# A change to a kernel

A Trainium2 kernel in raw Bass. Each change is traced through the code before it is run; then its result is given, and at the end why.

## The inputs

From the reference program:

~~~python
kernel_name = 'mk_macaron_d1_jaxref_r4_3e321f'
_drawn_inputs = setup_inputs
def setup_inputs(seed: int=0):
    np.random.seed(seed)
    _w = jnp.asarray
    def _L0_attn_setup():
        import jax, jax.numpy as jnp
        import numpy as np
        D_MODEL = 256
        N_HEADS = 16
        K_TOP = 64
        D_HEAD = D_MODEL // N_HEADS
        key = jax.random.key(seed)
        ks = jax.random.split(key, 9)
        B, L = (8, 1024)
        bound = 1.0 / np.sqrt(D_MODEL)
        lin = lambda k: jax.random.uniform(k, (D_MODEL, D_MODEL), jnp.float32, -bound, bound)
        vec = lambda k: jax.random.uniform(k, (D_MODEL,), jnp.float32, -bound, bound)
        return {'query': jax.random.normal(ks[0], (B, L, D_MODEL), jnp.float32), 'Wq': lin(ks[1]), 'bq': vec(ks[2]), 'Wk': lin(ks[3]), 'bk': vec(ks[4]), 'Wv': lin(ks[5]), 'bv': vec(ks[6]), 'Wo': lin(ks[7]), 'bo': vec(ks[8])}
    _L0_attn_in = _L0_attn_setup()
    def _L0_ffn_setup():
        import jax, jax.numpy as jnp
        import numpy as np
        B, S, H, E = (2, 2048, 256, 8)
        SCALE = 0.5
        key = jax.random.key(seed)
        k1, k2 = jax.random.split(key)
        x = jax.random.normal(k1, (B, S, H), dtype=jnp.float32)
        gate_w = jax.random.normal(k2, (E, H), dtype=jnp.float32) * 0.02
        coeff = SCALE * (1.0 + 0.05 * jnp.arange(E, dtype=jnp.float32))
        expert_w = coeff[:, None, None] * jnp.eye(H, dtype=jnp.float32)
        return {'x': x, 'gate_w': gate_w, 'expert_w': expert_w}
    _L0_ffn_in = _L0_ffn_setup()
    _d = {'L0_attn_query': _L0_attn_in['query'], 'L0_attn_Wq': _L0_attn_in['Wq'], 'L0_attn_bq': _L0_attn_in['bq'], 'L0_attn_Wk': _L0_attn_in['Wk'], 'L0_attn_bk': _L0_attn_in['bk'], 'L0_attn_Wv': _L0_attn_in['Wv'], 'L0_attn_bv': _L0_attn_in['bv'], 'L0_attn_Wo': _L0_attn_in['Wo'], 'L0_attn_bo': _L0_attn_in['bo'], 'L0_ffn_gate_w': _L0_ffn_in['gate_w'], 'L0_ffn_expert_w': _L0_ffn_in['expert_w']}
    _x0 = _d['L0_attn_query']
    _d['L0_attn_query'] = jax.random.normal(jax.random.fold_in(jax.random.key(seed), 1), (16, 1024, 256), dtype=_x0.dtype)
    del _x0
    return _d
def setup_inputs(seed=0):
    import zlib
    import numpy as np
    out = dict(_drawn_inputs(seed))
    spreads = {}
    factors = {'L0_attn_Wq': 5.775,
     'L0_attn_bq': 7.62,
     'L0_attn_Wk': 8.0,
     'L0_attn_bk': 8.0,
     'L0_attn_Wv': 8.0,
     'L0_attn_bv': 7.388,
     'L0_attn_Wo': 4.629,
     'L0_attn_bo': 2.874}
    for name, (base, spread) in spreads.items():
        noise = np.random.default_rng([zlib.crc32(name.encode()), seed]).standard_normal(out[name].shape)
        drawn = base * np.exp(spread * noise) if base else spread * noise
        out[name] = jnp.asarray(drawn.astype(out[name].dtype))
    for name, factor in factors.items():
        out[name] = (out[name] * factor).astype(out[name].dtype)
    return out
~~~

## The kernel

This version passes the check below. Parts that the changes do not touch are left out, as marked.

~~~python
import numpy as np
import concourse.bass as bass
from concourse import mybir
from contextlib import ExitStack
F32 = mybir.dt.float32
ALU = mybir.AluOpType
ACT = mybir.ActivationFunctionType
AX = mybir.AxisListType
P = 128
B, L, D = 16, 1024, 256
H = 16
DH = D // H
NF = L // 2 + 1
KTOP = 64
E = 8
KB = D // P
NJ = 4
HL = L // 2
# ... lines 19 to 24 stand in the diff
    fwd = np.zeros((P, 2, NJ, 512))
    for h in range(2):
        for j in range(NJ):
            t = (512 * h + 4 * p + j)[:, None]
            if j % 2 == 0:
# ... lines 30 to 35 left out
    cinv = np.zeros((P, 2, 2, 512))
    sinv = np.zeros((P, 2, 2, 512))
# ... lines 38 to 42 left out
            sinv[:, par, qt] = wt * np.sin(w * ((f * t) % L))
    cnyq = (np.where(t % 2 == 0, 1.0, -1.0) / L)[None, :]
    head = (np.arange(KB)[None, :] * P + p[:, None]) // DH
    ind = (head[:, :, None] == np.arange(H)).astype(np.float64)
    indt = ind.transpose(2, 1, 0)
# ... lines 48 to 55 stand in the diff
        def _(sp):
            for s in sems:
                sp.sem_inc(s, 1)
class Chain:
    def __init__(self, eng, sem, before):
        self.eng, self.sem, self.before, self.k = eng, sem, before, 0
    def link(self, ins):
        self.k += 1
        ins.then_inc(self.sem, 1)
        self.eng.wait_ge(self.sem, self.before + self.k + 1)
    def link_hold(self, ins, turn):
        self.k += 1
        ins.then_inc(self.sem, 1)
        self.eng.wait_ge(self.sem, self.before + self.k + 1)
        self.eng.sem_inc(turn, 1)
def layer_norm_stats(nc, ch, turn, stats, mv, x3, n):
    for r in range(n):
        ins = nc.vector.bn_stats(stats[:, r, :], x3[:, r, :])
    ch.link_hold(ins, turn)
    for r in range(n):
        ins = nc.vector.bn_aggr(mv[:, r, :], stats[:, r, :])
    ch.link(ins)
def rsqrt_refine(nc, ch, var, root, r0, tmp):
    ch.link(nc.vector.reciprocal(r0, root))
    ch.link(nc.vector.tensor_tensor(tmp, r0, r0, ALU.mult))
    ch.link(nc.vector.tensor_tensor(tmp, tmp, var, ALU.mult))
    ch.link(nc.vector.tensor_scalar(tmp, tmp, -0.5, 1.5, ALU.mult, ALU.add))
    ch.link(nc.vector.tensor_tensor(r0, r0, tmp, ALU.mult))
LN_STEPS = 2 + 1 + 5
def setup_weights(nc, w, args, cst):
# ... lines 86 to 91 stand in the diff
        evacuated = ctx.enter_context(nc.semaphore("setup_evacuated"))
        scaled = ctx.enter_context(nc.semaphore("setup_scaled"))
        start_at_one(nc, [loaded, transposed, evacuated, scaled])
# ... lines 95 to 101 stand in the diff
        for i, k in enumerate(("bq", "bk", "bv")):
            loads.append((w["bias"][:, i, :], args["L0_attn_" + k].rearrange("(k p) -> p k", p=P)))
        loads.append((w["bo"][0:1, :], args["L0_attn_bo"].rearrange("(a d) -> a d", a=1)))
        total = 16 * len(loads)
        groups = E * KB
        @block.sync
        def _(sp):
            with nc.allow_non_contiguous_dma(reason="three bias vectors, once"):
                for dst, src in loads:
                    sp.dma_start(dst, src).then_inc(loaded, 16)
# ... lines 112 to 117 stand in the diff
                    pe.wait_ge(evacuated, g - 1 + 1)
                for fb in range(KB):
                    ins = nc.tensor.transpose(pt[g % 2][:, fb * P:(fb + 1) * P], raw[:, e, fb, k * P:(k + 1) * P],
                                              w["ident"][:, :])
# ... lines 122 to 128 left out
        def _(act):
            for g in range(groups):
                e, k = g // KB, g % KB
                act.wait_ge(transposed, g + 1 + 1)
                nc.scalar.copy(w["expert"][:, k, e * D:(e + 1) * D], pt[g % 2][:, 0:D]).then_inc(evacuated, 1)
            act.wait_ge(transposed, groups + 1 + 1)
            nc.scalar.copy(w["gate"][:, :], pt[0][:, 0:KB * E]).then_inc(evacuated, 1)
            act.wait_ge(evacuated, groups + 1 + 1)
        @block.vector
        def _(dve):
# ... lines 139 to 284 stand in the diff
        sems = []
        sem = lambda name: sems.append(ctx.enter_context(nc.semaphore(f"sp_{name}"))) or sems[-1]
        x = [sb(f"x{u}", [P, 2 * NJ, D]) for u in range(2)]
        n = [sb(f"n{u}", [P, 2 * NJ, D]) for u in range(2)]
        stats = sb("stats", [P, 2 * NJ, 6])
        mv = sb("mv", [P, 2 * NJ, 2])
        var, root, rstd, tmp = (sb(k, [P, 2 * NJ]) for k in ("var", "root", "rstd", "tmp"))
        even = sb("even", [P, KB, 512])
        X = sb("X", [P, KB, 2 * L // 2])
# ... lines 294 to 300 left out
        x_in = [sem(f"x_in{u}") for u in range(2)]
        es_out = [sem(f"es_out{u}") for u in range(2)]
        names = ("var_ready root_ready n_ready dft_ready even_ready X_ready proj_ready q_ready v_ready k_used "
                 "nyq_ready nyq_used sq_ready mag_in mag_ready qk_ready sums_ready es_ready ln_step dve_step pool_step").split()
        S = {k: sem(k) for k in names}
        turn = sem("turn")
        start_at_one(nc, sems)
        block = ctx.enter_context(nc.Block())
        PAIRS = B // 2
        seq = src.rearrange("(b h p j) c -> b p h (j c)", b=B, h=2, j=NJ)
        c0 = 4 * KB
        @block.sync
        def _(sp):
            def load(i, u):
                sp.dma_start(x[u][:, :, :].rearrange("p (h j) c -> p h (j c)", h=2),
                             seq[bass.ds(2 * i + u, 1), :, :, :].rearrange("a p h c -> (a p) h c")).then_inc(x_in[u], 16)
            def store(i, u):
                b = 2 * i + u
                sp.wait_ge(S["es_ready"], 4 * (b + 1) + 1)
                sp.sem_inc(turn, 1)
                sp.dma_start(es[bass.ds(b * H, H), :], esb[u][:, :]).then_inc(es_out[u], 16)
            for u in range(2):
                load(0, u)
            with sp.Fori(0, PAIRS - 1) as i:
                for u in range(2):
                    sp.wait_ge(S["n_ready"], 2 * i + u + 1 + 1)
# ... lines 327 to 335 left out
        def _(dve):
            def normalise(i, b, u):
                dve.wait_ge(x_in[u], 16 * (i + 1) + 1)
                ch = Chain(dve, S["ln_step"], b * LN_STEPS)
                layer_norm_stats(nc, ch, turn, stats, mv, x[u], 2 * NJ)
                ch.link(nc.vector.tensor_scalar(var[:, :], mv[:, :, 1], EPS, None, ALU.add))
                dve.sem_inc(S["var_ready"], 1)
                dve.wait_ge(S["root_ready"], b + 1 + 1)
                rsqrt_refine(nc, ch, var[:, :], root[:, :], rstd[:, :], tmp[:, :])
                for r in range(2 * NJ):
                    ins = nc.vector.tensor_scalar(n[u][:, r, :], x[u][:, r, :], mv[:, r, 0:1], rstd[:, r:r + 1],
                                                  ALU.subtract, ALU.mult)
                ins.then_inc(S["n_ready"], 1)
# ... lines 349 to 361 left out
            def scores(b):
                for m in range(KB):
# ... lines 364 to 369 left out
                    ch = Chain(dve, S["dve_step"], (KB * b + m))
# ... lines 371 to 389 left out
        def _(act):
# ... lines 391 to 444 left out
        def _(pool):
            def squares(b):
                for m in range(KB):
                    if m == 0:
                        pool.wait_ge(S["mag_ready"], KB * b + 1)
                    pool.wait_ge(S["q_ready"], KB * b + m + 1 + 1)
                    nc.gpsimd.tensor_tensor(sq[:, m, :], q[:, m, :], q[:, m, :], ALU.mult).then_inc(S["sq_ready"], 1)
                    pool.wait_ge(S["sq_ready"], KB * b + m + 1 + 1)
                    nc.gpsimd.tensor_tensor(sq[:, m, 1:512], sq[:, m, 1:512], sq[:, m, 513:1024],
                                            ALU.add).then_inc(S["mag_in"], 1)
            with pool.Fori(0, B) as b:
                squares(b)
# ... lines 457 to 501 left out
                        ins = nc.tensor.matmul(out, w["ind"][:, m * H:(m + 1) * H], val[:, m, lo:lo + n_],
                                               start=(m == 0), stop=(m == KB - 1))
# ... lines 504 to 515 left out
def selection_stage(nc, es, attn, outside):
    with ExitStack() as ctx:
        sb = lambda name, shape: ctx.enter_context(nc.sbuf_tensor(f"sel_{name}", shape, F32))
        sems = []
        sem = lambda name: sems.append(ctx.enter_context(nc.semaphore(f"sel_{name}"))) or sems[-1]
        G = B * H // P
        row = [sb(f"row{g}", [P, 2 * NF]) for g in range(G)]
# ... lines 523 to 525 left out
        col = [sb(f"col{g}", [P, 4]) for g in range(G)]
        row_in = [sem(f"row_in{g}") for g in range(G)]
        step, max_ready, exp_ready, out_ready, stored = (sem(k) for k in ("step", "max_ready", "exp_ready", "out_ready", "stored"))
        turn = sem("turn")
        start_at_one(nc, sems)
        block = ctx.enter_context(nc.Block())
        @block.sync
        def _(sp):
            for g in range(G):
                sp.dma_start(row[g][:, :], es[g * P:(g + 1) * P, :]).then_inc(row_in[g], 16)
            for g in range(G):
                sp.wait_ge(out_ready, g + 1 + 1)
                sp.sem_inc(turn, 1)
                sp.dma_start(attn[g * P:(g + 1) * P, :], prob[g][:, :]).then_inc(stored, 16)
                sp.dma_start(outside[g * P:(g + 1) * P, :], outs[g][:, :]).then_inc(stored, 16)
            sp.wait_ge(stored, 32 * G + 1)
            sp.sem_inc(turn, 1)
# ... lines 543 to 564 left out
        def _(act):
            for g in range(G):
                act.wait_ge(max_ready, g + 1 + 1)
                nc.scalar.activation(prob[g][:, :], row[g][:, NF:2 * NF], ACT.Exp, bias=col[g][:, 1:2],
                                     scale=1.0 / DH ** 0.5, accum_out=col[g][:, 2:3]).then_inc(exp_ready, 1)
def synthesis_stage(nc, w, src, attn, outside, means, vspec, dst):
    with ExitStack() as ctx:
        sb = lambda name, shape: ctx.enter_context(nc.sbuf_tensor(f"sy_{name}", shape, F32))
        sems = []
        sem = lambda name: sems.append(ctx.enter_context(nc.semaphore(f"sy_{name}"))) or sems[-1]
        GS = 4
        R = GS * H
        G = B // GS
        x = [sb(f"x{u}", [P, 2, NJ * D]) for u in range(2)]
        at = [sb(f"at{u}", [H, NF]) for u in range(2)]
# ... lines 580 to 591 left out
        py = [ctx.enter_context(nc.psum_tensor(f"sy_py{i}", [P, 512], F32)) for i in range(2)]
        po = [ctx.enter_context(nc.psum_tensor(f"sy_po{i}", [P, 512], F32)) for i in range(4)]
        x_in = [sem(f"x_in{u}") for u in range(2)]
# ... lines 595 to 599 left out
        turn = sem("turn")
        start_at_one(nc, sems)
        block = ctx.enter_context(nc.Block())
        seq = src.rearrange("(b h p j) c -> b p h (j c)", b=B, h=2, j=NJ)
        oseq = dst.rearrange("(b h p j) c -> b p h (j c)", b=B, h=2, j=NJ)
        one = lambda ap, b: ap[bass.ds(b, 1), :, :, :].rearrange("a p h c -> (a p) h c")
# ... lines 606 to 629 left out
        def _(dve):
            def group(g):
# ... lines 632 to 634 left out
                for c in range(2):
                    for m in range(KB):
                        ins = nc.vector.tensor_tensor(
# ... lines 638 to 643 left out
                    ins = nc.vector.tensor_scalar(zb[:, s, :], z[:, :], w["rowsel"][:, s:s + 1], None, ALU.mult)
                ins.then_inc(S["zb_ready"], 1)
            def attend(g, b, s):
# ... lines 647 to 651 left out
                for m in range(KB):
                    ins = nc.vector.tensor_tensor(av[:, m, 512:513], py[0][:, m:m + 1],
# ... lines 654 to 661 left out
                dve.sem_inc(S["y_ready"], 1)
            def residual(g, b, s):
                u = s % 2
                dve.wait_ge(x_in[u], 16 * (2 * g + s // 2 + 1) + 1)
                ch = Chain(dve, S["acc_step"], 4 * b)
                for jj in range(2):
                    cols = slice(jj * 512, (jj + 1) * 512)
                    x0, x1 = x[u][:, 0, cols], x[u][:, 1, cols]
# ... lines 670 to 692 left out
        def _(act):
# ... lines 694 to 720 left out
        def _(pe):
# ... lines 722 to 748 left out
                            ins = nc.tensor.matmul(py[par][0:R, :], outT_nyq[:, :], w["cnyq"][:, :],
                                                   start=False, stop=True)
# ... lines 751 to 759 left out
                    nc.tensor.matmul(pa[m][:, :], w["indt"][:, m * P:(m + 1) * P], at[u][:, 0:512],
                                     start=True, stop=True).then_inc(S["spread_ready"], 1)
                for m in range(KB):
                    ins = nc.tensor.matmul(py[0][:, m:m + 1], w["indt"][:, m * P:(m + 1) * P], at[u][:, 512:513],
                                           start=True, stop=True)
# ... lines 765 to 781 left out
            def inverse(g, b, s):
                pe.wait_ge(S["y_ready"], b + 1 + 1)
# ... lines 784 to 792 left out
                                nc.tensor.matmul(out, w["cinv"][:, i * 512 + j * P:i * 512 + (j + 1) * P],
                                                 y[:, yt, :], start=(qt == 0), stop=False)
# ... lines 795 to 808 left out
def build(nc, args, cst, out):
    x1 = nc.dram_tensor("x1", (B * L, D), F32, kind="Internal").ap()
    x2 = nc.dram_tensor("x2", (B * L, D), F32, kind="Internal").ap()
    es = nc.dram_tensor("energy_score", (B * H, 2 * NF), F32, kind="Internal").ap()
    attn = nc.dram_tensor("attn", (B * H, NF), F32, kind="Internal").ap()
    outside = nc.dram_tensor("outside", (B * H, NF), F32, kind="Internal").ap()
    query = args["L0_attn_query"].rearrange("b l d -> (b l) d")
    out = out.rearrange("b l d -> (b l) d")
# ... lines 817 to 823 stand in the diff
        w["bo"] = ctx.enter_context(nc.sbuf_tensor("w_bo", [1, D], F32))
# ... lines 825 to 838 stand in the diff
    import concourse.bacc as bacc
    from concourse.bass_utils import run_bass_kernel_spmd
    nc = bacc.Bacc("TRN2", target_bir_lowering=False, num_devices=1)
    arrays, args, cst = {}, {}, {}
    for name in _INS:
        a = np.ascontiguousarray(inputs[name])
        arrays[name + "_dram"] = a
# ... lines 846 to 852 stand in the diff
    return r.results[0]["out_dram"]
~~~

## The check

Each version is built for the chip and then run in the instruction-level simulator with its race detector on. The run must end, and the outputs must be finite and agree with the reference within bounds. A version can fail by a data race, a semaphore race, a deadlock, NaN or inf, wrong values, a read of memory that it has not written, or a refusal by the build. The simulator fills memory that was never written with NaN and refuses most reads of bytes that still belong to an earlier tile.

## Change 1, to the kernel above

~~~diff
--- before.py
+++ after.py
@@ -19,6 +19,11 @@
 EPS = 1e-5
 NEG = -3.0e38
 TILES = B * L // P
+SLOTS = TILES + E
+BIG = 2000000
+F16 = mybir.dt.float16
+I32 = mybir.dt.int32
+U32 = mybir.dt.uint32
 def constants():
     p = np.arange(P)
     w = 2 * np.pi / L
@@ -48,8 +53,13 @@
     rowsel = ((p[:, None] % 64) // 16 == np.arange(4)).astype(np.float64)
     c = {"fwd": fwd.reshape(P, -1), "cinv": cinv.reshape(P, -1), "sinv": sinv.reshape(P, -1), "cnyq": cnyq,
          "ind": ind.reshape(P, -1), "indt": np.ascontiguousarray(indt).reshape(H, -1), "rowsel": rowsel,
-         "ident": np.eye(P), "rank": np.broadcast_to(E - np.arange(E), (P, E))}
-    return {k: np.ascontiguousarray(v, dtype=np.float32) for k, v in c.items()}
+         "ident": np.eye(P), "rank": np.broadcast_to(E - np.arange(E), (P, E)),
+         "low": 4 * p[:, None] + np.arange(NJ) + 1, "high": np.broadcast_to(np.arange(2 * B), (P, 2 * B))}
+    half = {"before": p[:, None] < p[None, :], "ones": np.ones((P, P)),
+            "iota": np.broadcast_to(np.arange(SLOTS), (P, SLOTS))}
+    c = {k: np.ascontiguousarray(v, dtype=np.float32) for k, v in c.items()}
+    c.update({k: np.ascontiguousarray(v, dtype=np.float16) for k, v in half.items()})
+    return c
 def start_at_one(nc, sems):
     with nc.Block() as block:
         @block.sync
@@ -86,6 +96,7 @@
     with ExitStack() as ctx:
         raw = ctx.enter_context(nc.sbuf_tensor("raw_experts", [P, E, KB, D], F32))
         graw = ctx.enter_context(nc.sbuf_tensor("raw_gate", [E, D], F32))
+        gmean = ctx.enter_context(nc.sbuf_tensor("gate_mean", [E, 1], F32))
         pt = [ctx.enter_context(nc.psum_tensor(f"setup_ps{i}", [P, 512], F32)) for i in range(2)]
         loaded = ctx.enter_context(nc.semaphore("setup_loaded"))
         transposed = ctx.enter_context(nc.semaphore("setup_transposed"))
@@ -95,7 +106,8 @@
         block = ctx.enter_context(nc.Block())
         loads = [(raw[:, :, :, :], args["L0_ffn_expert_w"].rearrange("e (k p) h -> p e k h", p=P)),
                  (graw[:, :], args["L0_ffn_gate_w"])]
-        for k in ("fwd", "cinv", "sinv", "cnyq", "ind", "indt", "rowsel", "ident", "rank"):
+        for k in ("fwd", "cinv", "sinv", "cnyq", "ind", "indt", "rowsel", "ident", "rank", "low", "high", "before",
+                  "ones", "iota"):
             loads.append((w[k][:, :], cst[k]))
         for k in ("Wq", "Wk", "Wv", "Wo"):
             loads.append((w[k][:, :, :], args["L0_attn_" + k].rearrange("(k p) n -> p k n", p=P)))
@@ -112,6 +124,7 @@
         @block.tensor
         def _(pe):
             pe.wait_ge(loaded, total + 1)
+            pe.wait_ge(scaled, 4 + 1)
             for g in range(groups):
                 e, k = g // KB, g % KB
                 if g >= 2:
@@ -139,146 +152,385 @@
             dve.wait_ge(loaded, total + 1)
             nc.vector.tensor_scalar(w["bias"][:, :, :], w["bias"][:, :, :], float(L), None, ALU.mult).then_inc(scaled, 1)
             nc.vector.tensor_scalar(w["bo"][:, :], w["bo"][:, :], float(L), None, ALU.mult).then_inc(scaled, 1)
-            dve.wait_ge(scaled, 2 + 1)
-def expert_stage(nc, tag, w, src, dst):
+            nc.vector.reduce_sum(gmean[:, :], graw[:, :], AX.X).then_inc(scaled, 1)
+            dve.wait_ge(scaled, 3 + 1)
+            nc.vector.scalar_tensor_tensor(out=graw[:, :], in0=gmean[:, 0:1].broadcast_to([E, D]), scalar=-1.0 / D,
+                                           in1=graw[:, :], op0=ALU.mult, op1=ALU.add).then_inc(scaled, 1)
+            dve.wait_ge(scaled, 4 + 1)
+def score_stage(nc, tag, w, src, chosen):
     with ExitStack() as ctx:
         sb = lambda name, shape: ctx.enter_context(nc.sbuf_tensor(f"{tag}_{name}", shape, F32))
         sems = []
         sem = lambda name: sems.append(ctx.enter_context(nc.semaphore(f"{tag}_{name}"))) or sems[-1]
-        x = [sb(f"x{u}", [P, D]) for u in range(2)]
-        n = [sb(f"n{u}", [P, D]) for u in range(2)]
-        nT = [sb(f"nT{u}", [P, D]) for u in range(2)]
-        y = [sb(f"y{u}", [P, D]) for u in range(2)]
-        stats = [sb(f"stats{u}", [P, 1, 6]) for u in range(2)]
-        mv = [sb(f"mv{u}", [P, 1, 2]) for u in range(2)]
-        small = [sb(f"small{u}", [P, 4]) for u in range(2)]
-        pick = [sb(f"pick{u}", [P, 2, E]) for u in range(2)]
-        psE = [ctx.enter_context(nc.psum_tensor(f"{tag}_psE{g}", [P, 512], F32)) for g in range(4)]
-        psT = [ctx.enter_context(nc.psum_tensor(f"{tag}_psT{u}", [P, 512], F32)) for u in range(2)]
+        NX = 4
+        R = 2 * NJ // 2
+        x = [sb(f"x{u}", [P, 2 * NJ, D]) for u in range(NX)]
+        xT = [sb(f"xT{r}", [P, 2, KB, P]) for r in range(R)]
+        best, code = sb("best", [P, 2 * NJ]), sb("code", [P, 2 * NJ])
+        hit = sb("hit", [P, 2 * NJ, E])
+        psT = [ctx.enter_context(nc.psum_tensor(f"{tag}_psT{r}", [P, 512], F32)) for r in range(R)]
         psS = [ctx.enter_context(nc.psum_tensor(f"{tag}_psS{u}", [P, 512], F32)) for u in range(2)]
-        x_in = [sem(f"x_in{u}") for u in range(2)]
-        y_out = [sem(f"y_out{u}") for u in range(2)]
-        var_ready, root_ready, n_ready = sem("var_ready"), sem("root_ready"), sem("n_ready")
-        nT_in_psum, nT_ready = sem("nT_in_psum"), sem("nT_ready")
-        scores_ready, experts_ready, bank_used = sem("scores_ready"), sem("experts_ready"), sem("bank_used")
-        y_ready, ln_step, pick_step = sem("y_ready"), sem("ln_step"), sem("pick_step")
-        turn = sem("turn")
+        x_in = [sem(f"x_in{u}") for u in range(NX)]
+        xT_in_psum, xT_ready, scores_ready, chosen_ready, step, turn = (
+            sem(k) for k in ("xT_in_psum", "xT_ready", "scores_ready", "chosen_ready", "step", "turn"))
         start_at_one(nc, sems)
         block = ctx.enter_context(nc.Block())
-        PAIRS = TILES // 2
-        PICK_STEPS = 1 + 4 + E
-        rows = lambda ap, t: ap[bass.ds(t * P, P), :]
+        seq = src.rearrange("(b h p j) c -> b p h (j c)", b=B, h=2, j=NJ)
         @block.sync
         def _(sp):
             def load(i, u):
-                sp.dma_start(x[u][:, :], rows(src, 2 * i + u)).then_inc(x_in[u], 16)
-            def store(i, u):
-                sp.wait_ge(y_ready, 2 * i + u + 1 + 1)
-                sp.sem_inc(turn, 1)
-                sp.dma_start(rows(dst, 2 * i + u), y[u][:, :]).then_inc(y_out[u], 16)
-            for u in range(2):
+                sp.dma_start(x[u][:, :, :].rearrange("p (h j) c -> p h (j c)", h=2),
+                             seq[bass.ds(NX * i + u, 1), :, :, :].rearrange("a p h c -> (a p) h c")).then_inc(x_in[u], 16)
+            for u in range(NX):
                 load(0, u)
-            with sp.Fori(0, PAIRS - 1) as i:
-                for u in range(2):
-                    store(i, u)
+            with sp.Fori(0, B // NX - 1) as i:
+                for u in range(NX):
+                    sp.wait_ge(xT_in_psum, R * (NX * i + u + 1) + 1)
+                    sp.sem_inc(turn, 1)
                     load(i + 1, u)
-            for u in range(2):
-                store(PAIRS - 1, u)
-            for u in range(2):
-                sp.wait_ge(y_out[u], 16 * PAIRS + 1)
-                sp.sem_inc(turn, 1)
+        @block.tensor
+        def _(pe):
+            def transpose(b, u, r):
+                for c in range(2):
+                    for k in range(KB):
+                        ins = nc.tensor.transpose(psT[r][:, (2 * c + k) * P:(2 * c + k + 1) * P],
+                                                  x[u][:, 2 * r + c, k * P:(k + 1) * P], w["ident"][:, :])
+                ins.then_inc(xT_in_psum, 1)
+            def scores(b, u, r):
+                pe.wait_ge(xT_ready, R * b + r + 1 + 1)
+                for c in range(2):
+                    at = (2 * r + c) * E
+                    for k in range(KB):
+                        ins = nc.tensor.matmul(psS[u % 2][:, at:at + E], xT[r][:, c, k, :],
+                                               w["gate"][:, k * E:(k + 1) * E], start=(k == 0), stop=(k == KB - 1))
+                if r == R - 1:
+                    ins.then_inc(scores_ready, 1)
+            pe.sem_inc(chosen_ready, 2)
+            with pe.Fori(0, B // NX) as i:
+                for u in range(NX):
+                    b = NX * i + u
+                    pe.wait_ge(x_in[u], 16 * (i + 1) + 1)
+                    transpose(b, u, 0)
+                    transpose(b, u, 1)
+                    pe.wait_ge(chosen_ready, b + 1 + 1)
+                    scores(b, u, 0)
+                    for r in range(2, R):
+                        transpose(b, u, r)
+                        scores(b, u, r - 1)
+                    scores(b, u, R - 1)
         @block.scalar
         def _(act):
-            def root(t, u):
-                act.wait_ge(var_ready, t + 1 + 1)
-                nc.scalar.activation(small[u][:, 1:2], small[u][:, 0:1], ACT.Sqrt).then_inc(root_ready, 1)
-            def evacuate(t, u):
-                act.wait_ge(nT_in_psum, t + 1 + 1)
-                nc.scalar.copy(nT[u][:, :], psT[u][:, 0:D]).then_inc(nT_ready, 1)
-            root(0, 0)
-            evacuate(0, 0)
-            with act.Fori(0, PAIRS - 1) as i:
-                for u in range(2):
-                    root(2 * i + u + 1, 1 - u)
-                    evacuate(2 * i + u + 1, 1 - u)
-            root(TILES - 1, 1)
-            evacuate(TILES - 1, 1)
+            with act.Fori(0, B) as b:
+                for r in range(R):
+                    act.wait_ge(xT_in_psum, R * b + r + 1 + 1)
+                    nc.scalar.copy(xT[r][:, :, :, :].rearrange("p a k q -> p (a k q)"),
+                                   psT[r][:, :]).then_inc(xT_ready, 1)
         @block.vector
         def _(dve):
-            def normalise(i, t, u):
-                dve.wait_ge(x_in[u], 16 * (i + 1) + 1)
-                ch = Chain(dve, ln_step, t * LN_STEPS)
-                layer_norm_stats(nc, ch, turn, stats[u], mv[u], x[u][:, :].rearrange("p (a d) -> p a d", a=1), 1)
-                ch.link(nc.vector.tensor_scalar(small[u][:, 0:1], mv[u][:, 0, 1:2], EPS, None, ALU.add))
-                dve.sem_inc(var_ready, 1)
-                dve.wait_ge(root_ready, t + 1 + 1)
-                rsqrt_refine(nc, ch, small[u][:, 0:1], small[u][:, 1:2], small[u][:, 2:3], small[u][:, 3:4])
-                nc.vector.tensor_scalar(n[u][:, :], x[u][:, :], mv[u][:, 0, 0:1], small[u][:, 2:3],
-                                        ALU.subtract, ALU.mult).then_inc(n_ready, 1)
-            def choose(i, t, u):
-                ch = Chain(dve, pick_step, t * PICK_STEPS)
-                dve.wait_ge(n_ready, t + 1 + 1)
-                dve.wait_ge(y_out[u], 16 * i + 1)
-                ch.link(nc.vector.scalar_tensor_tensor(out=y[u][:, :], in0=n[u][:, :], scalar=0.5, in1=x[u][:, :],
-                                                       op0=ALU.mult, op1=ALU.add))
-                dve.wait_ge(scores_ready, t + 1 + 1)
-                m, one = pick[u][:, 0, :], pick[u][:, 1, :]
-                ch.link(nc.vector.reduce_max(small[u][:, 0:1], psS[u][:, 0:E], AX.X))
-                ch.link(nc.vector.scalar_tensor_tensor(out=m, in0=psS[u][:, 0:E], scalar=small[u][:, 0:1],
-                                                       in1=w["rank"][:, :], op0=ALU.is_equal, op1=ALU.mult))
-                ch.link(nc.vector.reduce_max(small[u][:, 1:2], m, AX.X))
-                ch.link(nc.vector.tensor_scalar(one, w["rank"][:, :], small[u][:, 1:2], 0.5,
-                                                ALU.is_equal, ALU.mult))
-                for e in range(E):
-                    g = e // 2
-                    if e % 2 == 0:
-                        dve.wait_ge(experts_ready, 4 * t + g + 1 + 1)
-                    ins = nc.vector.scalar_tensor_tensor(out=y[u][:, :], in0=psE[g][:, (e % 2) * D:(e % 2 + 1) * D],
-                                                         scalar=one[:, e:e + 1], in1=y[u][:, :],
-                                                         op0=ALU.mult, op1=ALU.add)
-                    ch.link(ins)
-                    if e % 2 == 1:
-                        dve.sem_inc(bank_used, 1)
-                dve.sem_inc(y_ready, 1)
-            normalise(0, 0, 0)
-            with dve.Fori(0, PAIRS - 1) as i:
-                normalise(i, 2 * i + 1, 1)
-                choose(i, 2 * i, 0)
-                normalise(i + 1, 2 * i + 2, 0)
-                choose(i, 2 * i + 1, 1)
-            normalise(PAIRS - 1, TILES - 1, 1)
-            choose(PAIRS - 1, TILES - 2, 0)
-            choose(PAIRS - 1, TILES - 1, 1)
+            with dve.Fori(0, B // 2) as i:
+                for u in range(2):
+                    b = 2 * i + u
+                    ch = Chain(dve, step, 5 * b)
+                    dve.wait_ge(scores_ready, b + 1 + 1)
+                    sc = psS[u][:, 0:2 * NJ * E].rearrange("p (t e) -> p t e", e=E)
+                    rank = w["rank"][:, :].unsqueeze(1).broadcast_to([P, 2 * NJ, E])
+                    wide = [P, 2 * NJ, E]
+                    ch.link(nc.vector.reduce_max(best[:, :], sc, AX.X))
+                    ch.link(nc.vector.tensor_tensor(hit[:, :, :], sc, best[:, :].unsqueeze(2).broadcast_to(wide),
+                                                    ALU.is_equal))
+                    ch.link(nc.vector.tensor_tensor(hit[:, :, :], hit[:, :, :], rank, ALU.mult))
+                    ch.link(nc.vector.reduce_max(code[:, :], hit[:, :, :], AX.X))
+                    ch.link(nc.vector.tensor_scalar(code[:, :], code[:, :], 1.0, None, ALU.max))
+                    nc.vector.tensor_tensor(chosen[:, bass.ds(b * 2 * NJ * E, 2 * NJ * E)].rearrange("p (t e) -> p t e", e=E),
+                                            rank, code[:, :].unsqueeze(2).broadcast_to(wide),
+                                            ALU.is_equal).then_inc(chosen_ready, 1)
+            dve.wait_ge(chosen_ready, B + 2 + 1)
+def routing_stage(nc, tag, w, chosen, index, expert_at):
+    with ExitStack() as ctx:
+        sb = lambda name, shape, dt=F32: ctx.enter_context(nc.sbuf_tensor(f"{tag}_{name}", shape, dt))
+        sems = []
+        sem = lambda name: sems.append(ctx.enter_context(nc.semaphore(f"{tag}_{name}"))) or sems[-1]
+        T = TILES
+        count = [sb(f"count{i}", [P, E, T]) for i in range(2)]
+        first = sb("first", [P, E, T])
+        where = sb("where", [P, T, E])
+        slot, tile_of, row_of = sb("slot", [P, T]), sb("tile_of", [P, T]), sb("row_of", [P, T])
+        ints = sb("ints", [P, T], I32)
+        ints2 = sb("ints2", [P, T], I32)
+        pad_i = sb("pad_i", [P, E], I32)
+        padded = sb("padded", [P, E])
+        ends = [sb(f"ends{i}", [P, E]) for i in range(2)]
+        base = sb("base", [P, E])
+        at_row = [sb(f"at_row{j}", [P, P], F16) for j in range(NJ)]
+        at_tile = [sb(f"at_tile{j}", [P, 2, SLOTS], F16) for j in range(NJ)]
+        low, empty = sb("low", [P, SLOTS]), sb("empty", [P, SLOTS])
+        past = sb("past", [1, SLOTS, E])
+        past_sum = sb("past_sum", [1, SLOTS])
+        ps_rank = ctx.enter_context(nc.psum_tensor(f"{tag}_rank", [P, T * E], F32))
+        ps_tot = ctx.enter_context(nc.psum_tensor(f"{tag}_tot", [P, T * E], F32))
+        ps_index = ctx.enter_context(nc.psum_tensor(f"{tag}_index", [P, 2 * SLOTS], F32))
+        counted, step, placed, used, hot = (sem(k) for k in ("counted", "step", "placed", "used", "hot"))
+        start_at_one(nc, sems)
+        block = ctx.enter_context(nc.Block())
+        QS = TILES // NJ
         @block.tensor
         def _(pe):
-            def transpose(t, u):
-                pe.wait_ge(n_ready, t + 1 + 1)
-                for k in range(KB):
-                    ins = nc.tensor.transpose(psT[u][:, k * P:(k + 1) * P], n[u][:, k * P:(k + 1) * P],
-                                              w["ident"][:, :])
+            for tab, out in (("before", ps_rank), ("ones", ps_tot)):
+                for c in range(0, T * E, 512):
+                    ins = nc.tensor.matmul(out[:, c:c + 512], w[tab][:, :], chosen[:, c:c + 512], start=True, stop=True)
+            ins.then_inc(counted, 1)
+            def place(q, first_, last_):
+                for j in range(NJ):
+                    pe.wait_ge(hot, NJ * q + j + 1 + 1)
+                    nc.tensor.matmul(ps_index[:, :], at_row[j][:, :], at_tile[j][:, :, :].rearrange("p a s -> p (a s)"),
+                                     start=(first_ and j == 0), stop=(last_ and j == NJ - 1)).then_inc(used, 1)
+            place(0, True, False)
+            with pe.Fori(1, QS - 1) as q:
+                place(q, False, False)
+            place(QS - 1, False, True)
+        @block.vector
+        def _(dve):
+            ch = Chain(dve, step, 0)
+            V = nc.vector
+            dve.wait_ge(counted, 1 + 1)
+            tot = ps_tot[:, :].rearrange("p (t e) -> p e t", e=E)
+            ch.link(V.tensor_copy(count[0][:, :, :], tot))
+            src, dst = count
+            d = 1
+            while d < T:
+                V.tensor_copy(dst[:, :, 0:d], src[:, :, 0:d])
+                ch.link(V.tensor_tensor(dst[:, :, d:T], src[:, :, d:T], src[:, :, 0:T - d], ALU.add))
+                src, dst, d = dst, src, 2 * d
+            ch.link(V.tensor_scalar(pad_i[:, :], src[:, :, T - 1], float(P - 1), None, ALU.add))
+            ch.link(V.tensor_scalar(pad_i[:, :], pad_i[:, :], 7, 7, ALU.logical_shift_right, ALU.logical_shift_left))
+            ch.link(V.tensor_copy(padded[:, :], pad_i[:, :]))
+            ch.link(V.tensor_copy(ends[0][:, :], padded[:, :]))
+            esrc, edst = ends
+            d = 1
+            while d < E:
+                V.tensor_copy(edst[:, 0:d], esrc[:, 0:d])
+                ch.link(V.tensor_tensor(edst[:, d:E], esrc[:, d:E], esrc[:, 0:E - d], ALU.add))
+                esrc, edst, d = edst, esrc, 2 * d
+            ch.link(V.tensor_tensor(base[:, :], esrc[:, :], padded[:, :], ALU.subtract))
+            ch.link(V.tensor_tensor(first[:, :, :], src[:, :, :], tot, ALU.subtract))
+            ch.link(V.tensor_tensor(first[:, :, :], first[:, :, :],
+                                    base[:, :].unsqueeze(2).broadcast_to([P, E, T]), ALU.add))
+            ch.link(V.tensor_tensor(where[:, :, :], ps_rank[:, :].rearrange("p (t e) -> p t e", e=E),
+                                    first[:, :, :].rearrange("p e t -> p t e"), ALU.add))
+            ch.link(V.tensor_tensor(where[:, :, :], where[:, :, :], chosen[:, :].rearrange("p (t e) -> p t e", e=E),
+                                    ALU.mult))
+            ch.link(V.reduce_sum(slot[:, :], where[:, :, :], AX.X))
+            ch.link(V.tensor_copy(ints[:, :], slot[:, :]))
+            ch.link(V.tensor_scalar(ints2[:, :], ints[:, :], 7, None, ALU.logical_shift_right))
+            V.tensor_copy(tile_of[:, :], ints2[:, :])
+            ch.link(V.tensor_scalar(ints[:, :], ints[:, :], P - 1, None, ALU.bitwise_and))
+            ch.link(V.tensor_copy(row_of[:, :], ints[:, :]))
+            ch.link(V.tensor_scalar(base[:, :], esrc[:, :], 1.0 / P, None, ALU.mult))
+            ch.link(V.tensor_tensor(past[:, :, :], w["iota"][0:1, :].unsqueeze(2).broadcast_to([1, SLOTS, E]),
+                                    base[0:1, :].unsqueeze(1).broadcast_to([1, SLOTS, E]), ALU.is_ge))
+            ch.link(V.reduce_sum(past_sum[:, :], past[:, :, :], AX.X))
+            ch.link(V.tensor_scalar(expert_at[:, :], past_sum[:, :], float(E - 1), float(D), ALU.min, ALU.mult))
+            def one_hots(q):
+                for j in range(NJ):
+                    t = NJ * q + j
+                    if not (isinstance(q, int) and q == 0):
+                        dve.wait_ge(used, NJ * (q - 1) + j + 1 + 1)
+                    row, tile = row_of[:, bass.ds(t, 1)], tile_of[:, bass.ds(t, 1)]
+                    V.tensor_scalar(at_row[j][:, :], w["iota"][:, 0:P], row, None, ALU.is_equal)
+                    V.tensor_scalar(at_tile[j][:, 0, :], w["iota"][:, :], tile, w["low"][:, j:j + 1],
+                                    ALU.is_equal, ALU.mult)
+                    V.tensor_scalar(at_tile[j][:, 1, :], w["iota"][:, :], tile, w["high"][:, bass.ds(q, 1)],
+                                    ALU.is_equal, ALU.mult).then_inc(hot, 1)
+            one_hots(0)
+            with dve.Fori(1, QS) as q:
+                one_hots(q)
+            dve.wait_ge(used, TILES + 1)
+            ch.link(V.tensor_copy(low[:, :], ps_index[:, 0:SLOTS]))
+            V.tensor_scalar(empty[:, :], low[:, :], 0.0, float(BIG), ALU.is_equal, ALU.mult)
+            ch.link(V.scalar_tensor_tensor(out=low[:, :], in0=ps_index[:, SLOTS:2 * SLOTS], scalar=512.0,
+                                           in1=low[:, :], op0=ALU.mult, op1=ALU.add))
+            ch.link(V.scalar_tensor_tensor(out=index[:, :], in0=low[:, :], scalar=-1.0, in1=empty[:, :],
+                                           op0=ALU.add, op1=ALU.add))
+def expert_stage(nc, tag, w, index, expert_at, src, dst):
+    with ExitStack() as ctx:
+        sb = lambda name, shape, dt=F32: ctx.enter_context(nc.sbuf_tensor(f"{tag}_{name}", shape, dt))
+        sems = []
+        sem = lambda name: sems.append(ctx.enter_context(nc.semaphore(f"{tag}_{name}"))) or sems[-1]
+        NB, AHEAD = 8, 6
+        ROUNDS = SLOTS // NB
+        x = [sb(f"x{k}", [P, D]) for k in range(NB)]
+        y = [sb(f"y{k}", [P, D]) for k in range(NB)]
+        n = [sb(f"n{k}", [P, 2, D]) for k in range(2)]
+        nT = [sb(f"nT{k}", [P, 2, KB, P]) for k in range(2)]
+        gather_at = [sb(f"gather_at{k}", [P, 1], I32) for k in range(NB)]
+        scatter_at = [sb(f"scatter_at{k}", [P, 1], I32) for k in range(NB)]
+        stats, mv = sb("stats", [P, 2, 6]), sb("mv", [P, 2, 2])
+        var, root, rstd, tmp = (sb(k, [P, 2]) for k in ("var", "root", "rstd", "tmp"))
+        psT = [ctx.enter_context(nc.psum_tensor(f"{tag}_psT{k}", [P, 512], F32)) for k in range(2)]
+        psY = [ctx.enter_context(nc.psum_tensor(f"{tag}_psY{k}", [P, 512], F32)) for k in range(4)]
+        gathered = [ctx.enter_context(nc.semaphore(f"{tag}_gathered{k}")) for k in range(NB)]
+        scattered = [ctx.enter_context(nc.semaphore(f"{tag}_scattered{k}")) for k in range(NB)]
+        cleared, gather_at_ready, scatter_at_ready, var_ready, root_ready, n_ready = (
+            sem(k) for k in ("cleared", "gather_at_ready", "scatter_at_ready", "var_ready", "root_ready", "n_ready"))
+        nT_in_psum, nT_ready, product_ready, y_ready, ln_step, y_step, turn = (
+            sem(k) for k in ("nT_in_psum", "nT_ready", "product_ready", "y_ready", "ln_step", "y_step", "turn"))
+        start_at_one(nc, sems)
+        block = ctx.enter_context(nc.Block())
+        first = lambda i: isinstance(i, int) and i == 0
+        last = lambda i: isinstance(i, int) and i == ROUNDS - 1
+        @block.gpsimd
+        def _(pool):
+            def gather(i, k):
+                pool.wait_ge(gather_at_ready, NB * i + k + 1 + 1)
+                pool.sem_inc(turn, 1)
+                pool.indirect_dma_start(out=x[k][:, :], out_offset=None, in_=src,
+                                        in_offset=bass.IndirectOffsetOnAxis(ap=gather_at[k][:, 0:1], axis=0),
+                                        bounds_check=B * L - 1, oob_is_err=False).then_inc(gathered[k], 16)
+            def scatter(i, k):
+                pool.wait_ge(y_ready, NB * i + k + 1 + 1)
+                pool.sem_inc(turn, 1)
+                pool.wait_ge(scatter_at_ready, NB * i + k + 1 + 1)
+                pool.sem_inc(turn, 1)
+                pool.indirect_dma_start(out=dst, out_offset=bass.IndirectOffsetOnAxis(ap=scatter_at[k][:, 0:1], axis=0),
+                                        in_=y[k][:, :], in_offset=None,
+                                        bounds_check=B * L - 1, oob_is_err=False).then_inc(scattered[k], 16)
+            def round_(i):
+                for k in range(NB):
+                    a = k + AHEAD
+                    if a < NB:
+                        gather(i, a)
+                    elif not last(i):
+                        gather(i + 1, a - NB)
+                    scatter(i, k)
+            pool.wait_ge(cleared, 1 + 1)
+            for k in range(AHEAD):
+                gather(0, k)
+            with pool.Fori(0, ROUNDS - 1) as i:
+                round_(i)
+            round_(ROUNDS - 1)
+            for k in range(NB):
+                pool.wait_ge(scattered[k], 16 * ROUNDS)
+        @block.scalar
+        def _(act):
+            def place_gather(i, k):
+                if not first(i):
+                    act.wait_ge(gathered[k], 16 * i)
+                    act.sem_inc(turn, 1)
+                nc.scalar.copy(gather_at[k][:, :], index[:, bass.ds(NB * i + k, 1)]).then_inc(gather_at_ready, 1)
+            def place_scatter(i, k):
+                if not first(i):
+                    act.wait_ge(scattered[k], 16 * i)
+                    act.sem_inc(turn, 1)
+                nc.scalar.copy(scatter_at[k][:, :], index[:, bass.ds(NB * i + k, 1)]).then_inc(scatter_at_ready, 1)
+            def pair(i, g):
+                at = NB // 2 * i + g
+                act.wait_ge(var_ready, at + 1 + 1)
+                nc.scalar.activation(root[:, :], var[:, :], ACT.Sqrt).then_inc(root_ready, 1)
+                act.wait_ge(nT_in_psum, at + 1 + 1)
+                nc.scalar.copy(nT[g % 2][:, :, :, :].rearrange("p a k q -> p (a k q)"),
+                               psT[g % 2][:, :]).then_inc(nT_ready, 1)
+            def round_(i):
+                for g in range(NB // 2):
+                    for k in (2 * g, 2 * g + 1):
+                        a = k + AHEAD
+                        if a < NB:
+                            place_gather(i, a)
+                        elif not last(i):
+                            place_gather(i + 1, a - NB)
+                        place_scatter(i, k)
+                    pair(i, g)
+            for k in range(AHEAD):
+                place_gather(0, k)
+            round_(0)
+            with act.Fori(1, ROUNDS - 1) as i:
+                round_(i)
+            round_(ROUNDS - 1)
+        @block.vector
+        def _(dve):
+            def normalise(i, g):
+                at = NB // 2 * i + g
+                ch = Chain(dve, ln_step, LN_STEPS * at)
+                for c in range(2):
+                    dve.wait_ge(gathered[2 * g + c], 16 * (i + 1))
+                    ins = nc.vector.bn_stats(stats[:, c, :], x[2 * g + c][:, :])
+                ch.link_hold(ins, turn)
+                for c in range(2):
+                    ins = nc.vector.bn_aggr(mv[:, c, :], stats[:, c, :])
+                ch.link(ins)
+                ch.link(nc.vector.tensor_scalar(var[:, :], mv[:, :, 1], EPS, None, ALU.add))
+                dve.sem_inc(var_ready, 1)
+                dve.wait_ge(root_ready, at + 1 + 1)
+                rsqrt_refine(nc, ch, var[:, :], root[:, :], rstd[:, :], tmp[:, :])
+                for c in range(2):
+                    ins = nc.vector.tensor_scalar(n[g % 2][:, c, :], x[2 * g + c][:, :], mv[:, c, 0:1],
+                                                  rstd[:, c:c + 1], ALU.subtract, ALU.mult)
+                ins.then_inc(n_ready, 1)
+            def finish(i, g):
+                for c in range(2):
+                    k = 2 * g + c
+                    s = NB * i + k
+                    ch = Chain(dve, y_step, s)
+                    dve.wait_ge(product_ready, s + 1 + 1)
+                    if not first(i):
+                        dve.wait_ge(scattered[k], 16 * i)
+                    ch.link(nc.vector.tensor_tensor(y[k][:, :], psY[k % 4][:, 0:D], n[g % 2][:, c, :], ALU.add))
+                    nc.vector.scalar_tensor_tensor(out=y[k][:, :], in0=y[k][:, :], scalar=0.5, in1=x[k][:, :],
+                                                   op0=ALU.mult, op1=ALU.add).then_inc(y_ready, 1)
+            def round_(i):
+                for g in range(NB // 2):
+                    if g + 1 < NB // 2:
+                        normalise(i, g + 1)
+                    elif not last(i):
+                        normalise(i + 1, 0)
+                    finish(i, g)
+            for k in range(NB):
+                ins = nc.vector.memset(x[k][:, :], 0.0)
+            ins.then_inc(cleared, 1)
+            normalise(0, 0)
+            round_(0)
+            with dve.Fori(1, ROUNDS - 1) as i:
+                round_(i)
+            round_(ROUNDS - 1)
+        @block.tensor
+        def _(pe):
+            def transpose(i, g):
+                pe.wait_ge(n_ready, NB // 2 * i + g + 1 + 1)
+                for c in range(2):
+                    for k in range(KB):
+                        ins = nc.tensor.transpose(psT[g % 2][:, (2 * c + k) * P:(2 * c + k + 1) * P],
+                                                  n[g % 2][:, c, k * P:(k + 1) * P], w["ident"][:, :])
                 ins.then_inc(nT_in_psum, 1)
-            def products(t, u):
-                pe.wait_ge(nT_ready, t + 1 + 1)
-                for k in range(KB):
-                    ins = nc.tensor.matmul(psS[u][:, 0:E], nT[u][:, k * P:(k + 1) * P],
-                                           w["gate"][:, k * E:(k + 1) * E], start=(k == 0), stop=(k == KB - 1))
-                ins.then_inc(scores_ready, 1)
-                for g in range(4):
-                    pe.wait_ge(bank_used, 4 * t + g + 1 + 1)
+            def product(i, g):
+                pe.wait_ge(nT_ready, NB // 2 * i + g + 1 + 1)
+                if not (first(i) and g < 2):
+                    pe.wait_ge(y_ready, NB * i + 2 * g - 2 + 1)
+                for c in range(2):
+                    s = NB * i + 2 * g + c
+                    col = pe.value_load(expert_at[0:1, bass.ds(s, 1)], min_val=0, max_val=(E - 1) * D)
                     for k in range(KB):
-                        ins = nc.tensor.matmul(psE[g][:, :], nT[u][:, k * P:(k + 1) * P],
-                                               w["expert"][:, k, g * 512:(g + 1) * 512],
-                                               start=(k == 0), stop=(k == KB - 1))
-                    ins.then_inc(experts_ready, 1)
-            pe.sem_inc(bank_used, 4)
+                        ins = nc.tensor.matmul(psY[(2 * g + c) % 4][:, 0:D], nT[g % 2][:, c, k, :],
+                                               w["expert"][:, k, bass.ds(col, D)], start=(k == 0), stop=(k == KB - 1))
+                    ins.then_inc(product_ready, 1)
+            def round_(i):
+                for g in range(NB // 2):
+                    if g + 1 < NB // 2:
+                        transpose(i, g + 1)
+                    elif not last(i):
+                        transpose(i + 1, 0)
+                    product(i, g)
             transpose(0, 0)
-            with pe.Fori(0, PAIRS - 1) as i:
-                for u in range(2):
-                    transpose(2 * i + u + 1, 1 - u)
-                    products(2 * i + u, u)
-            transpose(TILES - 1, 1)
-            products(TILES - 2, 0)
-            products(TILES - 1, 1)
+            round_(0)
+            with pe.Fori(1, ROUNDS - 1) as i:
+                round_(i)
+            round_(ROUNDS - 1)
+def routed_experts(nc, tag, w, src, dst):
+    with ExitStack() as ctx:
+        index = ctx.enter_context(nc.sbuf_tensor(f"{tag}_index_of_slots", [P, SLOTS], I32))
+        expert_at = ctx.enter_context(nc.sbuf_tensor(f"{tag}_expert_of_tile", [1, SLOTS], I32))
+        chosen = ctx.enter_context(nc.sbuf_tensor(f"{tag}_chosen", [P, TILES * E], F16))
+        score_stage(nc, tag + "s", w, src, chosen)
+        routing_stage(nc, tag + "r", w, chosen, index, expert_at)
+        expert_stage(nc, tag + "e", w, index, expert_at, src, dst)
 def spectra_stage(nc, w, src, es, means, vspec):
     with ExitStack() as ctx:
         sb = lambda name, shape: ctx.enter_context(nc.sbuf_tensor(f"sp_{name}", shape, F32))
@@ -817,7 +1069,7 @@
     with ExitStack() as ctx:
         w = {}
         for k, a in cst.items():
-            w[k] = ctx.enter_context(nc.sbuf_tensor(f"w_{k}", list(a.shape), F32))
+            w[k] = ctx.enter_context(nc.sbuf_tensor(f"w_{k}", list(a.shape), a.dtype))
         for k in ("Wq", "Wk", "Wv", "Wo"):
             w[k] = ctx.enter_context(nc.sbuf_tensor(f"w_{k}", [P, KB, D], F32))
         w["bias"] = ctx.enter_context(nc.sbuf_tensor("w_bias", [P, 3, KB], F32))
@@ -825,14 +1077,14 @@
         w["gate"] = ctx.enter_context(nc.sbuf_tensor("w_gate", [P, KB * E], F32))
         w["expert"] = ctx.enter_context(nc.sbuf_tensor("w_expert", [P, KB, E * D], F32))
         setup_weights(nc, w, args, cst)
-        expert_stage(nc, "ffn1", w, query, x1)
+        routed_experts(nc, "ffn1", w, query, x1)
         with ExitStack() as mid:
             means = mid.enter_context(nc.sbuf_tensor("means", [P, 2, KB, B], F32))
             vspec = mid.enter_context(nc.sbuf_tensor("vspec", [P, KB, B * NF], F32))
             spectra_stage(nc, w, x1, es, means, vspec)
             selection_stage(nc, es, attn, outside)
             synthesis_stage(nc, w, x1, attn, outside, means, vspec, x2)
-        expert_stage(nc, "ffn2", w, x2, out)
+        routed_experts(nc, "ffn2", w, x2, out)
 _INS = ["L0_attn_query", "L0_attn_Wq", "L0_attn_bq", "L0_attn_Wk", "L0_attn_bk", "L0_attn_Wv", "L0_attn_bv",
         "L0_attn_Wo", "L0_attn_bo", "L0_ffn_gate_w", "L0_ffn_expert_w"]
 def kernel(**inputs):
@@ -846,7 +1098,7 @@
         args[name] = nc.dram_tensor(name + "_dram", a.shape, mybir.dt.from_np(a.dtype), kind="ExternalInput").ap()
     for name, a in constants().items():
         arrays["c_" + name] = a
-        cst[name] = nc.dram_tensor("c_" + name, a.shape, F32, kind="ExternalInput").ap()
+        cst[name] = nc.dram_tensor("c_" + name, a.shape, mybir.dt.from_np(a.dtype), kind="ExternalInput").ap()
     out = nc.dram_tensor("out_dram", (B, L, D), F32, kind="ExternalOutput").ap()
     build(nc, args, cst, out)
     r = run_bass_kernel_spmd(nc, [arrays], core_ids=[0])
~~~

### Trace

1. Hunks in order.
- Constants: SLOTS = 128 + 8 = 136, BIG, dtypes; new tables `low`, `high` (F32) and `before`, `ones`, `iota` (F16).
- Setup: `gmean`, the new loads, two more `scaled` increments, and a PE wait on `scaled`.
- The old expert stage is replaced by `score_stage` (x, xT, 4+2 banks), `routing_stage` (counts, one-hots, three PSUM tensors), `expert_stage` (indirect gather and scatter, 2+4 banks) and `routed_experts`.
- `build` and `kernel`: `a.dtype`, `from_np`, two calls renamed.

2. Setup. DVE increments `scaled` for bias, bo and `reduce_sum(gmean)`, waits 3+1, rewrites `graw` in place, then increments again. PE waits `scaled` 4+1 (start 1 plus four) before any transpose, so raw `graw` is not transposed early. `total = 16 * len(loads)` grows with the list. Every new table is loaded under its own key, with the same dtype in DRAM and SBUF. Closes.

3. Does removing the mean from the gate keep the choice? The layer-normed score is rstd·(x−mean)·g, which equals rstd·x·(g−mean(g)). rstd is positive, so the arg max is unchanged apart from rounding near ties. A flip there only swaps experts of nearly equal score, whose diagonals differ by 0.05 steps of 0.5. Closes as a small effect.

4. Score stage, PE. R = 4, NX = 4, i runs 0..3. Trip b=0: wait x_in[0] ≥ 17, transposes into psT[0] and psT[1], then `chosen_ready` ≥ 2. The value is 1+2 = 3, so it passes. b=1 waits 3 and passes; b=2 waits 4, which needs DVE's increment for b=0, the last user of psS[0]. b=15 waits 17, DVE's 14th increment (b=13). DVE's last wait, B+2+1 = 19, equals 1+2+16. DVE's increments follow `scores_ready`, which follows PE's own `sem_inc`, so those two sources are ordered.

5. Are psT and xT reused safely? transpose(b,0) comes after scores(b−1,3), which waited `xT_ready` 4(b−1)+4+1, so all four copies are out. ACT writes xT[r] for b only after transpose(b,r), behind the matmuls of b−1. The Trainium skill says matmuls start and complete in program order. x[u] reloads after `xT_in_psum` ≥ 4(4i+u+1)+1. Each score group in psS finishes its k=0,1 pair before the next `start`, so clearing the bank's bits loses no open sum. Closes.

6. Score stage, DVE. Five links match `5 * b`. `sc` is PSUM and the second operand SBUF, so only one tensor input is PSUM. `code` is at least 1, so every token has exactly one hot entry. Chosen tile 8b+4h+j holds token 1024b+512h+4p+j, matching x's load.

7. Routing banks: ps_rank and ps_tot are 1024·4 = 4096 B, two banks each; ps_index is 272·4 = 1088 B, one bank. Each count matmul writes 512 columns, one bank. `before`[p,m] = p<m gives the rank within a tile. The prefix scan takes d = 1..64 over t. The unlinked `tensor_copy` before each linked add could look unordered against the next read. It precedes that add on DVE's FIFO queue, and the next read waits for the add's completion. Closes.

8. Numbers. Padding is (count+127)>>7<<7 in int32. Total tiles are at most 128+8 = 136, so every slot fits. `tile_of` = slot>>7, `row_of` = slot&127; `past` counts the ends not above s, capped at 7, times 256. `low` reaches 4·127+3+1 = 512, `high` 31, iota 135, all exact in F16. `index` = 512·high + low − 1 is the token of step 6. An empty place gives 1999999, beyond B·L−1 yet exact in fp32, so ACT's copy keeps it.

9. One-hot loop. At q=1, j=0 DVE waits `used` ≥ 2, the matmul of t=0; q=31, j=3 waits 125. PE waits `hot` 4q+j+2. Only t=0 has start, only t=127 has stop. DVE reads ps_index after `used` ≥ 129. The two pointer scalars, `tile` and `low`/`high`, are both fp32. The last combine reads ps_index as its only PSUM input. Closes.

10. Expert stage counts. ROUNDS = 17. `gathered` and `scattered` are left out of `sems`, so they start at 0, and their waits (16·i, 16·(i+1), 16·17) carry no +1. That agrees with the skill's rule that a DMA semaphore be 0 at first DMA use. LN links are 2+1+5 = 8, and y has one link per slot.

11. Can a gather overwrite x still being read? Pool issues gather(i+1,0) at k=2, after scatter(i,1) waited `y_ready` ≥ 8i+3, so slot 0's final read is done. In general x[k−2] is refilled after y of k−1. gather(i,6) at k=0 follows scatter(i−1,7). Skipped rows hold the memset zeros or old finite rows; `cleared` orders the memsets before the first gather. Closes.

12. Offset columns and y. ACT rewrites gather_at[k] after `gathered[k]` ≥ 16i, scatter_at[k] after `scattered[k]` ≥ 16i, and DVE rewrites y[k] after the latter too. Each next DMA on a semaphore follows these waits through the ready counters, so two DMAs never share one in flight.

13. PE and ACT. transpose g+1 reuses the psT bank of g−1, after product g−1 waited its `nT_ready`. product(i,g) waits `y_ready` 8i+2g−2+1, covering the prior users of banks (2g)%4 and (2g+1)%4. n[g%2] is rewritten after finish(g−2), behind those transposes. `root` and `var` alternate through `root_ready`. `col` lies in 0..1792 and 1792+256 = 2048 fits.

14. Deadlock. Start: gathers 0..5, normalise 0 and 1, ACT pair 0, PE transpose 0 and 1, product 0, finish 0. normalise(0,3) needs gathers 6 and 7; pool issues 7 after scatter(0,0), whose y came from finish(0,0). normalise(i+1,0) needs gather(i+1,1), after scatter(i,2), after finish(i,1). ACT's waits for round i refer to DMAs of round i−1 or already issued gathers of round i. At the last round no gather is prefetched on any engine. No cycle.

15. Several scatters to `dst` may fly at once. Live indices are unique, since each token has one slot, and empty ones are dropped by the bounds check, so no row is written twice and all 16384 are written. How the detector sizes an indirect write cannot be read from the code. Pool waits all of `scattered` before the block ends, so later reads are safe.

16. Space: the new permanent tables add about 1 KiB; the rest is scoped to its stage or to `routed_experts`. Lines 122–128 are left out, but the gate transpose there follows the new PE wait.

17. Forecast. No fault was found on the printed lines. The riskiest new access is the gather into x[k], closed by `pool.wait_ge(y_ready, NB * i + k + 1 + 1)` of the preceding scatter. The residual doubt is concurrent scatters to one DRAM tensor and builder rules on the indirect or dynamic operands. A pass is expected.

Verdict before the run: it passes the check (chance of passing: 75 in 100).

### Result

The version passed the check.

## Why change 1 passed

A near version was refused by the build:

~~~text
ValueError: Not accumulating in float32! This might be a precision bug. Fix or silence `with nc.allow_low_precision(reason=...):`
  line 1075, in build: routed_experts(nc, "ffn1", w, query, x1)
  line 527, in routed_experts: routing_stage(nc, tag + "r", w, chosen, index, expert_at)
  line 291, in routing_stage: @block.vector
  line 322, in _: ch.link(V.tensor_reduce(ints[:, :], where[:, :, :], axis=AX.X, op=ALU.add))
~~~

From that version to this one:

~~~diff
--- before.py
+++ after.py
@@ -320,5 +320,6 @@
             ch.link(V.tensor_tensor(where[:, :, :], where[:, :, :], chosen[:, :].rearrange("p (t e) -> p t e", e=E),
                                     ALU.mult))
-            ch.link(V.tensor_reduce(ints[:, :], where[:, :, :], axis=AX.X, op=ALU.add))
+            ch.link(V.reduce_sum(slot[:, :], where[:, :, :], AX.X))
+            ch.link(V.tensor_copy(ints[:, :], slot[:, :]))
             ch.link(V.tensor_scalar(ints2[:, :], ints[:, :], 7, None, ALU.logical_shift_right))
             V.tensor_copy(tile_of[:, :], ints2[:, :])
@@ -415,8 +416,10 @@
                 if not first(i):
                     act.wait_ge(gathered[k], 16 * i)
+                    act.sem_inc(turn, 1)
                 nc.scalar.copy(gather_at[k][:, :], index[:, bass.ds(NB * i + k, 1)]).then_inc(gather_at_ready, 1)
             def place_scatter(i, k):
                 if not first(i):
                     act.wait_ge(scattered[k], 16 * i)
+                    act.sem_inc(turn, 1)
                 nc.scalar.copy(scatter_at[k][:, :], index[:, bass.ds(NB * i + k, 1)]).then_inc(scatter_at_ready, 1)
             def pair(i, g):
@@ -500,5 +503,6 @@
             def product(i, g):
                 pe.wait_ge(nT_ready, NB // 2 * i + g + 1 + 1)
-                pe.wait_ge(y_ready, NB * i + 2 * g + 1)
+                if not (first(i) and g < 2):
+                    pe.wait_ge(y_ready, NB * i + 2 * g - 2 + 1)
                 for c in range(2):
                     s = NB * i + 2 * g + c
@@ -516,5 +520,6 @@
                     product(i, g)
             transpose(0, 0)
-            with pe.Fori(0, ROUNDS - 1) as i:
+            round_(0)
+            with pe.Fori(1, ROUNDS - 1) as i:
                 round_(i)
             round_(ROUNDS - 1)
~~~

The easiest place to break was the slot number of each token. `where` is F32 `[P, T, E]`, its masked row holds one live entry out of E = 8, and the sum must end as an int32 so that `logical_shift_right` and `bitwise_and` can split it. This version sums in float32, `V.reduce_sum(slot[:, :], where[:, :, :], AX.X)`, with `slot` allocated F32, and converts afterwards in `V.tensor_copy(ints[:, :], slot[:, :])`. Slots are at most 136·128 − 1 = 17407, whole numbers that float32 holds exactly.

The near version did both in one instruction, `V.tensor_reduce(ints[:, :], where[:, :, :], axis=AX.X, op=ALU.add)`, with `ints` declared I32. The message names that line: "Not accumulating in float32!". The message and the repair fit one rule: a `tensor_reduce` with add whose output is not float32, here int32, is refused unless `nc.allow_low_precision` silences it. The other sum in the routing, into `past_sum`, also goes to an F32 tile, and only the later min and multiply writes the I32 `expert_at`.

The refusal ended the build, so nothing of the near version ran. The remaining order, such as gathers behind `pool.wait_ge(y_ready, NB * i + k + 1 + 1)`, closes by the counts.

The trace in hindsight. The forecast was right. Steps 4, 9, 11, 13 and 14 decided it; recounted, their values hold: `chosen_ready` ends at 19, `used` at 129, gather(i+1,0) follows 8i+3, and the bank wait 8i+2g−2+1 covers slots up to 8i+2g−3. No step's conclusion proves false here. The last sentence but one of step 14 is too broad: in the last round Pool still issues gathers 6 and 7 of that round, at k = 0 and 1, and only the next round's gathers are skipped, so the absence of a cycle stands.

One gap: step 8 takes the slot as an integer without testing the dtype of the sum that makes it, the point on which the near version was refused. Step 17 only names "builder rules on the indirect or dynamic operands". Step 3's small effect of ties was an estimate, and step 16 touched left-out lines. The pass settles, for this build and simulator, the doubts over concurrent scatters and dynamic operands; on a chip, not run.

To carry over. When a routing change turns a masked sum into integer indices, check the output dtype of every add reduction: sum into a float32 tile and convert to int32 in a separate copy, after confirming that the largest value is exact in float32.
